# A change to a kernel

A Trainium2 kernel in Tile. Each change is traced through the code before it is run; then its result is given, and at the end why.

## The reference

~~~python
import numpy as np
import jax
import jax.numpy as jnp
def _softmax(x, axis=-1):
    return jax.nn.softmax(x, axis=axis)
def _gelu(x):
    return jax.nn.gelu(x, approximate=True)
def _silu(x):
    return jax.nn.silu(x)
def _sigmoid(x):
    return jax.nn.sigmoid(x)
def _layernorm(x, axis=-1, eps=1e-05):
    m = jnp.mean(x, axis=axis, keepdims=True)
    v = jnp.var(x, axis=axis, keepdims=True)
    return (x - m) / jnp.sqrt(v + eps)
def _scatter_add(tgt, idx, src, axis=0):
    return tgt.at[idx].add(src)
def _segment_sum(src, seg, n):
    return jax.ops.segment_sum(src, seg, n)
kernel_name = 'mk_gnn_resnorm_d1_gnn_r16_4ca5b6'
def setup_inputs(seed: int=0):
    np.random.seed(seed)
    _w = jnp.asarray
    def _rec_inputs():
        import jax
        import jax.numpy as jnp
        _gk = jax.random.key(seed)
        x = -0.0002221 + 1 * jax.random.normal(jax.random.fold_in(_gk, 1), (3125, 768), jnp.float32)
        _s = jax.random.randint(jax.random.fold_in(_gk, 2), (25000,), 0, 3125, jnp.int32)
        _d = jax.random.randint(jax.random.fold_in(_gk, 3), (25000,), 0, 3125, jnp.int32)
        _loop = jnp.arange(3125, dtype=jnp.int32)
        src = jnp.concatenate([_s, _d, _loop])
        dst = jnp.concatenate([_d, _s, _loop])
        _o = jnp.argsort(dst, stable=True)
        src = src[_o]
        dst = dst[_o]
        edge_type_3 = jax.random.randint(jax.random.fold_in(_gk, 12), (53125,), 0, 3, jnp.int32)
        return (x, src, dst, edge_type_3)
    x, src, dst, edge_type_3 = _rec_inputs()
    def _L0_gnn_setup():
        import jax, jax.numpy as jnp
        import numpy as np
        NEG_SLOPE = 0.2
        EPS = 1e-16
        N_NODES = 2048
        N_EDGES = 10000
        DIM = 768
        HEADS1 = 4
        OUT1 = DIM // HEADS1
        HEADS2 = 1
        OUT2 = DIM
        N_REL = 3
        def rgat_conv(x, W, q, k, b, src, dst, etype, heads, out_ch, n_nodes):
            xr = jnp.einsum('nd,rdf->rnf', x, W)
            oi = xr[etype, dst]
            oj = xr[etype, src]
            qi = oi @ q
            kj = oj @ k
            alpha = jax.nn.leaky_relu(qi + kj, NEG_SLOPE)
            m = jax.ops.segment_max(alpha, dst, num_segments=n_nodes)
            e = jnp.exp(alpha - m[dst])
            z = jax.ops.segment_sum(e, dst, num_segments=n_nodes)
            a = e / (z[dst] + EPS)
            msg = (a[:, :, None] * oj.reshape(-1, heads, out_ch)).reshape(-1, heads * out_ch)
            out = jax.ops.segment_sum(msg, dst, num_segments=n_nodes)
            return out + b
        key = jax.random.key(seed)
        ks = jax.random.split(key, 12)
        s = 0.02
        return {'x': jax.random.normal(ks[0], (N_NODES, DIM), dtype=jnp.float32), 'edge_index': jax.random.randint(ks[1], (2, N_EDGES), 0, N_NODES, dtype=jnp.int64), 'edge_type': jax.random.randint(ks[2], (N_EDGES,), 0, N_REL, dtype=jnp.int64), 'W1': jax.random.normal(ks[3], (N_REL, DIM, HEADS1 * OUT1), dtype=jnp.float32) * s, 'q1': jax.random.normal(ks[4], (HEADS1 * OUT1, HEADS1), dtype=jnp.float32) * s, 'k1': jax.random.normal(ks[5], (HEADS1 * OUT1, HEADS1), dtype=jnp.float32) * s, 'b1': jnp.zeros((HEADS1 * OUT1,), dtype=jnp.float32), 'W2': jax.random.normal(ks[6], (N_REL, DIM, HEADS2 * OUT2), dtype=jnp.float32) * s, 'q2': jax.random.normal(ks[7], (HEADS2 * OUT2, HEADS2), dtype=jnp.float32) * s, 'k2': jax.random.normal(ks[8], (HEADS2 * OUT2, HEADS2), dtype=jnp.float32) * s, 'b2': jnp.zeros((HEADS2 * OUT2,), dtype=jnp.float32)}
    _L0_gnn_all = _L0_gnn_setup()
    _L0_gnn_in = {k: v for k, v in _L0_gnn_all.items() if k in ('W1', 'q1', 'k1', 'b1', 'W2', 'q2', 'k2', 'b2')}
    del _L0_gnn_all
    return {'x': x, 'src': src, 'dst': dst, 'edge_type_3': edge_type_3, 'L0_gnn_W1': _L0_gnn_in['W1'], 'L0_gnn_q1': _L0_gnn_in['q1'], 'L0_gnn_k1': _L0_gnn_in['k1'], 'L0_gnn_b1': _L0_gnn_in['b1'], 'L0_gnn_W2': _L0_gnn_in['W2'], 'L0_gnn_q2': _L0_gnn_in['q2'], 'L0_gnn_k2': _L0_gnn_in['k2'], 'L0_gnn_b2': _L0_gnn_in['b2']}
def reference(x, src, dst, edge_type_3, L0_gnn_W1, L0_gnn_q1, L0_gnn_k1, L0_gnn_b1, L0_gnn_W2, L0_gnn_q2, L0_gnn_k2, L0_gnn_b2):
    import jax
    import jax.numpy as jnp
    def _L0_gnn_ref(x, edge_index, edge_type, W1, q1, k1, b1, W2, q2, k2, b2):
        import jax, jax.numpy as jnp
        import numpy as np
        NEG_SLOPE = 0.2
        EPS = 1e-16
        N_NODES = 2048
        N_EDGES = 10000
        DIM = 768
        HEADS1 = 4
        OUT1 = DIM // HEADS1
        HEADS2 = 1
        OUT2 = DIM
        N_REL = 3
        def rgat_conv(x, W, q, k, b, src, dst, etype, heads, out_ch, n_nodes):
            xr = jnp.einsum('nd,rdf->rnf', x, W)
            oi = xr[etype, dst]
            oj = xr[etype, src]
            qi = oi @ q
            kj = oj @ k
            alpha = jax.nn.leaky_relu(qi + kj, NEG_SLOPE)
            m = jax.ops.segment_max(alpha, dst, num_segments=n_nodes)
            e = jnp.exp(alpha - m[dst])
            z = jax.ops.segment_sum(e, dst, num_segments=n_nodes)
            a = e / (z[dst] + EPS)
            msg = (a[:, :, None] * oj.reshape(-1, heads, out_ch)).reshape(-1, heads * out_ch)
            out = jax.ops.segment_sum(msg, dst, num_segments=n_nodes)
            return out + b
        src, dst = (edge_index[0], edge_index[1])
        n = x.shape[0]
        h = rgat_conv(x, W1, q1, k1, b1, src, dst, edge_type, HEADS1, OUT1, n)
        h = jax.nn.elu(h)
        out = rgat_conv(h, W2, q2, k2, b2, src, dst, edge_type, HEADS2, OUT2, n)
        return out
    edge_index = jnp.stack([src, dst])
    x = _layernorm(x + _L0_gnn_ref(x, edge_index, edge_type_3, L0_gnn_W1, L0_gnn_q1, L0_gnn_k1, L0_gnn_b1, L0_gnn_W2, L0_gnn_q2, L0_gnn_k2, L0_gnn_b2), axis=-1)
    return x
_drawn_inputs = setup_inputs
def setup_inputs(seed=0):
    import zlib
    import numpy as np
    out = dict(_drawn_inputs(seed))
    spreads = {'L0_gnn_b1': (0.0, 0.1), 'L0_gnn_b2': (0.0, 0.1)}
    factors = {'L0_gnn_W1': 2.93, 'L0_gnn_q1': 8.0, 'L0_gnn_k1': 8.0, 'L0_gnn_q2': 8.0, 'L0_gnn_k2': 8.0}
    for name, (base, spread) in spreads.items():
        noise = np.random.default_rng([zlib.crc32(name.encode()), seed]).standard_normal(out[name].shape)
        drawn = base * np.exp(spread * noise) if base else spread * noise
        out[name] = jnp.asarray(drawn.astype(out[name].dtype))
    for name, factor in factors.items():
        out[name] = (out[name] * factor).astype(out[name].dtype)
    return out
~~~

## The kernel

This version passes the check below. Parts that the changes do not touch are left out, as marked.

~~~python
from contextlib import ExitStack
import concourse.bass as bass
import concourse.tile as tile
from concourse import mybir
from concourse._compat import with_exitstack
from concourse.masks import make_identity
F32 = mybir.dt.float32
F32R = mybir.dt.float32r
F16 = mybir.dt.float16
BF = mybir.dt.bfloat16
I32 = mybir.dt.int32
AF = mybir.ActivationFunctionType
ALU = mybir.AluOpType
AX = mybir.AxisListType
ENG = mybir.EngineType
PSUM = bass.MemoryType.PSUM
DRAM = bass.MemoryType.DRAM
P = 128
# ... lines 19 to 21 left out
BIG = float(2**100)
NOWHERE = 1 << 13
# ... lines 24 to 35 stand in the diff
    ctx: ExitStack,
    tc: tile.TileContext,
    x: bass.AP,
    src: bass.AP,
# ... lines 40 to 43 left out
):
    nc = tc.nc
    N, D = x.shape
    R = layers[0]["W"].shape[0]
    E = src.shape[0]
    NB = (N + P - 1) // P
    NP = NB * P
    DT = D // P
    HALF = D // 2
    l1, l2 = layers
    H1 = l1["H"]
    F1 = D // H1
    EP = 125
    ET = E // EP
    assert EP * ET == E and D % P == 0 and H1 == 4 and l2["H"] == 1 and R == 3
    RW = D + 4
# ... lines 60 to 77 stand in the diff
    row = keep.tile([P, P], F32, name="frow")
    G.iota(row, pattern=[[1, P]], base=0, channel_multiplier=0, allow_small_or_imprecise_dtypes=True)
    col = keep.tile([P, 1], F32, name="fcol")
    G.iota(col, pattern=[[0, 1]], base=0, channel_multiplier=1, allow_small_or_imprecise_dtypes=True)
# ... lines 82 to 95 stand in the diff
        c = work.tile(shape, F32, name="c3", bufs=2)
        V.tensor_copy(to[0], q)
        V.tensor_sub(c, q, to[0])
        V.tensor_copy(to[1], c)
        c2 = work.tile(shape, F32, name="c3", bufs=2)
        V.tensor_sub(c2, c, to[1])
        V.tensor_copy(to[2], c2)
    class Buffers:
# ... lines 104 to 117 left out
        def go(self):
            while self.waiting and self.spare:
                key = self.waiting.pop(0)
# ... lines 121 to 129 left out
    def prepare(work, bank, wide, half):
        def tile_(dt):
            return work.tile([EP, ET], dt, name="e", bufs=6)
# ... lines 133 to 140 stand in the diff
        V.memset(pad[:, 0:3], 8192.0 * BIG)
        V.memset(pad[:, 3], -BIG)
        V.memset(front, -BIG)
        V.memset(padb, 0.0)
        ones = work.tile([EP, 1], F32, name="ones")
        V.memset(ones, 1.0)
        yield
        def store(to, t):
            G.dma_start(to[FRONT:FRONT + E].rearrange("(p t) -> p t", p=EP), t)
        dB = tile_(F32)
        V.tensor_scalar(dB, di, BIG, None, op0=ALU.mult)
        store(ed_d[1], dB)
# ... lines 153 to 187 stand in the diff
        store(ed_d[3], df)
# ... lines 189 to 208 stand in the diff
        for i in range(DT // 2):
            pt = psum.tile([P, 2, 2 * P], F32, name=f"pt{i}", bufs=2)
# ... lines 211 to 215 left out
    def split_parts(work, pts, w, name="t"):
# ... lines 217 to 281 left out
    def nodes_kq(buf, pre, work, psum, bank, wk, kqs, wH, wL, qq, more, edges_ready):
# ... lines 283 to 318 left out
        def first(i):
# ... lines 320 to 354 left out
        for m in range(1, NCH + 2):
            if m >= NCH:
                place(m - 2, prod.pop(m - 2))
            elif m > 1:
                got[m] = turn(m)
# ... lines 360 to 371 stand in the diff
        if b in first_rows:
            i = rfirst[:, first_rows[b]]
# ... lines 374 to 382 stand in the diff
    a_st = {}
    xs = {}
# ... lines 385 to 397 stand in the diff
        if n < P:
            V.memset(xs[b], 0.0)
        nc.sync.dma_start(xs[b][:n], x[b * P:b * P + n, :])
    def second_weights(r, wH, wL):
        i = slice(r * DT, (r + 1) * DT)
        w = w2_d[r * DT * P:(r + 1) * DT * P, :].rearrange("(i p) (s c f) -> p s i c f", p=P, s=2, c=2)
        for c in range(2):
            for s, o in ((0, wH), (1, wL)):
                nc.scalar.dma_start(o.bitcast(F32)[:, i, c * HW:c * HW + HALF], w[:, s, :, c])
                yield
        V.tensor_copy(wH[:, i, HALF:HW], wkq2[:, i])
        V.tensor_sub(wL[:, i, HALF:HW], wkq2[:, i], wH[:, i, HALF:HW].bitcast(F32))
# ... lines 410 to 416 stand in the diff
            V.memset(t.rearrange("p (h f) -> p h f", h=H1)[:, :, F1:CW], 1.0)
        st = a_st
        def a_window(b):
            s = st[b]
            s["f"] = work.tile([H1 * SL, 3 * P + 1], F32, name="w", bufs=2)
            nc.sync.dma_start(s["f"], at(ed_d, 3, -P - 1, [[P, SL], [0, H1], [1, 3 * P + 1]], start(b, regs)))
# ... lines 423 to 443 stand in the diff
                            op=ALU.is_equal)
        def a_q2(b):
# ... lines 446 to 466 stand in the diff
            s = st[b]
            a = work.tile([P, SL, H1], F32, name="a", bufs=2)
            V.tensor_add(a, s["qe"], kts[b % 3])
            s["al"] = als[b % 2]
            V.scalar_tensor_tensor(s["al"][:, 1:SL + 1, :], a, NEG_SLOPE, a, op0=ALU.mult, op1=ALU.max)
        def a_max(b):
            s = st[b]
            pa = psum.tile([P, 512], F32, name="pa", bufs=1)
# ... lines 475 to 478 left out
        def a_scan(b):
            s = st[b]
            pa, f = s["pa"], s["f"]
            F, B = (share[i][:H1 * SL, b % 2 * HW:b % 2 * HW + n] for i, n in ((7, 3 * P), (8, 2 * P)))
# ... lines 483 to 485 left out
            s["e"] = work.tile([H1 * SL, P], F32, name="e", bufs=2)
            V.tensor_sub(s["e"], pa[:H1 * SL, P:2 * P], B[:, :P])
# ... lines 488 to 498 stand in the diff
        spare = {NB - 2: dict(name="kq2", bufs=1), NB - 1: dict(name="w2hl", bufs=1)}
        def d_turn(b):
            xr = xs.pop(b)
# ... lines 502 to 527 left out
        def d_row(b, r, c):
            po = st.pop(("po", b, r, c))
            if c == 0:
                n_rows.append(b)
            o = rows[len(n_rows) % 3]
            to = o.rearrange("p (h f) -> p h f", h=H1)[:, 2 * c:2 * c + 2, :F1]
            S.copy(to, po[:, :HALF].rearrange("p (h f) -> p h f", h=2))
# ... lines 535 to 540 stand in the diff
            if i == 0:
                for s, name in ((0, "k"), (1, "q")):
                    nc.sync.dma_start(kq2[:, s, :], l2[name].rearrange("f h -> h f").to_broadcast([P, D]))
            r, t = divmod(i, DT)
            w2[i] = share[3][:, :D]
            nc.sync.dma_start(w2[i], l2["W"][r, t * P:(t + 1) * P, :])
        def w_split(i):
# ... lines 548 to 551 left out
            for s in range(2):
                j = work.tile([P, D], BF, name="w2j", bufs=1)
# ... lines 554 to 572 stand in the diff
        def a_loads(b):
            a_load(pre, b)
        def a_loads2(b):
            a_load2(work, b)
        def x_next(b):
            x_load(pre, b)
        GB = NB - 4
# ... lines 580 to 594 stand in the diff
        for n in range(max(ev) + 1):
            for f, b in ev.get(n, ()):
                f(b)
            b, i = divmod(n, 6)
# ... lines 599 to 622 left out
    def phase2(work, psum, wH, wL):
# ... lines 624 to 626 left out
        gs = share
        NG = len(gs)
        rows = [work.tile([P, RW], F32, name=f"r2_{i}", bufs=1) for i in range(3)]
        for t in rows:
            V.memset(t[:, D + 2:D + 3], 1.0)
# ... lines 632 to 643 stand in the diff
        def whole(k):
            return k < 8 and k % 2 == 1
        def high(k):
            b, j = slot(k)
# ... lines 648 to 662 left out
        def low(k):
# ... lines 664 to 738 left out
        def d_row(b, r, c):
# ... lines 740 to 742 left out
            o = s["o"] = rows[(b * R + r) % 3] if c == 0 else s["o"]
            S.copy(o[:, c * HW:c * HW + wd], po[:, :wd])
            if c == 0:
                if r == 0:
# ... lines 747 to 772 stand in the diff
            when(e + 2 + SL, d_q, b)
        for k in range(max(ev) + 1):
            if k < NK:
# ... lines 776 to 787 left out
            for f, a in ev.get(k, []):
                f(*a)
            if k == NK + LAG:
# ... lines 791 to 814 stand in the diff
            s["f"] = work.tile([SL, 3 * P + 1], F32, name="f", bufs=2)
            nc.sync.dma_start(s["f"], at(ed_d, 3, -P - 1, [[P, SL], [1, 3 * P + 1]], r0))
            s["d"] = work.tile([1, CAP], BF, name="d", bufs=2)
            nc.sync.dma_start(s["d"], at(dr_d, 0, 0, [[CAP, 1], [1, CAP]], r0))
        def a_spread(b, i):
            s = blk[b]
            if i == 0:
                s["sT"] = work.tile([P, CAP], BF, name="sT", bufs=1)
# ... lines 823 to 826 left out
        def a_spread2(b, i):
            s = blk[b]
            bc, n = s["bc", i]
# ... lines 830 to 836 stand in the diff
                            op=ALU.is_equal)
        def a_q2(b):
            s = blk[b]
            nq = R * 3
            pq = s["pq"] = psum.tile([P, 512], F32, name="pq", bufs=1)
# ... lines 842 to 844 left out
        def a_q3(b):
            s = blk[b]
            oh = s["oh"]
            V.tensor_mul(oh, oh, s["pq"][:, :SL * R * 3].rearrange("p (j k) -> p j k", j=SL))
            s["qe"] = work.tile([P, SL], F32, name="qe", bufs=2)
            V.tensor_reduce(s["qe"], oh, AX.X, ALU.add)
# ... lines 851 to 859 stand in the diff
            pa = blk[b]["pa"] = psum.tile([P, 512], F32, name="pa", bufs=1)
            for c in range(3):
                T.transpose(pa[:SL, c * P:(c + 1) * P], als[b % 2][:, c:c + SL], ident)
        def a_scan(b):
            s = blk[b]
            pa, f = s["pa"], s["f"]
            F = work.tile([SL, 3 * P], F32, name="F", bufs=1)
# ... lines 867 to 875 left out
        def a_back(b):
            s = blk[b]
            T.transpose(s["pa"][:, 3 * P:3 * P + SL], s["e"], ident[:SL, :SL])
        def a_put(b):
# ... lines 880 to 883 left out
            V.tensor_scalar(s["np"], s["pa"][:, 3 * P:3 * P + SL], -1.0, None, op0=ALU.mult)
        def whole(k):
            return k % 3 == 0 if late(k) else k * WHOLE[0] % WHOLE[1] < WHOLE[0]
# ... lines 887 to 894 stand in the diff
                S.activation(sel, row, AF.Abs, bias=dl[:, b, j:j + 1], scale=-1.0)
                S.activation(sel, sel, AF.Relu, bias=p, scale=blk[b]["np"][:, j:j + 1])
# ... lines 897 to 901 left out
            (G if late(k) else V).tensor_scalar(sel, row, dl[:, b, j:j + 1], None, op0=ALU.is_equal)
            st[k] = [sel, H]
# ... lines 904 to 916 stand in the diff
            acc = blk[b]["acc"]
            for i, a in enumerate(parts):
# ... lines 919 to 943 left out
        def e_low(b):
            s = blk[b]
            sd = s["sd"]
            V.reciprocal(sd, sd)
            s["low"] = work.tile([P, 1], F32, name="low", bufs=2)
# ... lines 949 to 970 stand in the diff
                when(e + LAG + 20, x_load3, b + len(xbs))
            for d, f in ((1, e_y), (2, e_n), (5, e_sd), (6, e_low), (8, e_out)):
                when(e + LAG + d, f, b)
# ... lines 974 to 984 left out
    with tc.manual_schedule():
        with tc.tile_pool(name="share", bufs=1) as pool:
            share = [pool.tile([P, RW], F32, name=f"share{i}") for i in range(9)]
            two = pall.rearrange("p b j h -> p (b j h)")
            xbs = [t[:, :D] for t in share] + [two[:, i * D:(i + 1) * D] for i in range(2)]
            with tc.tile_pool(name="wbuf", bufs=1) as wbuf:
                wH = wbuf.tile([P, R * DT, D + 2], F32R, name="wH")
                wL = wbuf.tile([P, R * DT, D + 2], F32R, name="wL")
                with tc.tile_pool(name="pre", bufs=1) as pre:
                    qq = pre.tile([P, NB, H1, R], F32, name="qq")
                    with tc.tile_pool(name="work0", bufs=1) as work, tc.tile_pool(
                        name="psum0", bufs=1, space=PSUM
                    ) as psum:
                        bank = psum.tile([P, 512], F32, name="bank")
                        bits = prepare(work, bank, share[8], share[6].bitcast(BF))
                        def more(n):
                            for _ in range(n):
                                next(bits, None)
                        buf = Buffers()
                        more(1)
# ... lines 1005 to 1012 stand in the diff
                    with tc.tile_pool(name="work1", bufs=1) as work, tc.tile_pool(
                        name="psum1", bufs=1, space=PSUM
                    ) as psum:
                        phase1(pre, work, psum, wH, wL, qq)
                with tc.tile_pool(name="work2", bufs=1) as work, tc.tile_pool(name="psum2", bufs=1, space=PSUM) as psum:
                    phase2(work, psum, wH, wL)
            with tc.tile_pool(name="work3", bufs=1) as work, tc.tile_pool(name="psum3", bufs=1, space=PSUM) as psum:
                phase3(work, psum)
    return nc.values_load(flag, min_val=0, max_val=1 << 24)
# ... lines 1022 to 1031 left out
):
    nc = tc.nc
    N, D = x.shape
    R = layers[0]["W"].shape[0]
    E = src.shape[0]
    NB = (N + P - 1) // P
    NP = NB * P
    DT = D // P
    HALF = D // 2
    EP = 125
    ET = E // EP
    assert EP * ET == E and D % P == 0
    NS = (E + NB * P) // P + 1
# ... lines 1045 to 1047 left out
    dram = ctx.enter_context(tc.tile_pool(name="dram", bufs=1, space=DRAM))
    const = ctx.enter_context(tc.tile_pool(name="const", bufs=1))
    wpool = ctx.enter_context(tc.tile_pool(name="wpool", bufs=1))
    ident = const.tile([P, P], F32, name="ident")
# ... lines 1052 to 1057 left out
    col = const.tile([P, 1], F32, name="col")
    nc.gpsimd.iota(col, pattern=[[0, 1]], base=0, channel_multiplier=1,
                   allow_small_or_imprecise_dtypes=True)
    rec = const.tile([P, NS, 4], I32, name="rec")
    dl = const.tile([P, NS], F32, name="dl")
    first = const.tile([P, NS], F32, name="first")
# ... lines 1064 to 1094 left out
    def table_rows(ly, work):
        H = ly["H"]
        F = D // H
        rows = [work.tile([P, D + 2 * H], F32, name=f"row{i}", bufs=1) for i in range(3)]
# ... lines 1099 to 1101 left out
    def dense(ly, block, w, rows, tab, qtab, work, psum, before=None):
        H = ly["H"]
        F = D // H
        CW = HALF + H
        RW = D + 2 * H
        HC = max(H // 2, 1)
        n_rows = 0
        ahead = []
        for b in range(NB):
# ... lines 1111 to 1121 left out
            for r in range(R):
                o = rows[n_rows % 3]
                n_rows += 1
                for c in range(2):
# ... lines 1126 to 1129 left out
                    if H == 1:
                        to, feats = o[:, c * HALF:(c + 1) * HALF], po[:, :HALF]
                    else:
                        to = o[:, c * HC * (F + 1):(c + 1) * HC * (F + 1)].rearrange(
# ... lines 1134 to 1143 left out
    def count_edges(prep):
# ... lines 1145 to 1154 left out
        blk = prep.tile([EP, ET], I32, name="blk")
        nc.vector.tensor_single_scalar(blk, dsti, 7, op=ALU.logical_shift_right)
# ... lines 1157 to 1161 left out
        oh = prep.tile([EP, NB, ET], BF, name="oh")
# ... lines 1163 to 1172 left out
        cnt = prep.tile([EP, NB], F16, name="cnt")
# ... lines 1174 to 1176 left out
        ones = prep.tile([EP, P], F16, name="ones")
# ... lines 1178 to 1180 left out
        pc = psum.tile([P, 2, 64], F32, name="pc", bufs=1)
# ... lines 1182 to 1192 left out
        base = prep.tile([EP, NB], F32, name="base")
# ... lines 1194 to 1199 left out
        pi = prep.tile([EP, ET], I32, name="pi")
# ... lines 1201 to 1204 left out
        nc.vector.tensor_single_scalar(hi, pi, 7, op=ALU.logical_shift_right)
        to = prep.tile([EP, ET], I32, name="to")
        nc.vector.scalar_tensor_tensor(to, lo, float(NS), hi, op0=ALU.mult, op1=ALU.add)
# ... lines 1208 to 1220 left out
        last = prep.tile([P, NS], F32, name="last")
# ... lines 1222 to 1231 left out
        nc.vector.scalar_tensor_tensor(last, sb, float(P), last, op0=ALU.mult, op1=ALU.add)
        nc.vector.tensor_scalar(dest, last, col, None, op0=ALU.add)
        return scattered
    def read_slots(prep, psum, scattered):
        i = nc.gpsimd.dma_start(rec, rec_d.rearrange("(p k) c -> p k c", k=NS))
        whole = mybir.DependencyInfo(mybir.DependencyClass.Sync, mybir.DependencyReason.DATA)
        for j in scattered:
            tc.add_manual_dep(i.ins, j.name, whole, reason="every record is in place")
# ... lines 1240 to 1245 left out
            dr = prep.tile([P, P], BF, name="dr", bufs=2)
# ... lines 1247 to 1250 left out
    def edges(ly, tab, qtab, agg, work, psum):
        H = ly["H"]
        F = D // H
        RW = D + 2 * H
        AW = D + H if H > 1 else RW
# ... lines 1256 to 1260 left out
        st = {}
# ... lines 1262 to 1275 left out
            sT = work.tile([P, P], F32, name="sT", bufs=6)
# ... lines 1277 to 1284 left out
            pa = psum.tile([P, H, P], F32, name="pa", bufs=2)
# ... lines 1286 to 1294 left out
            nc.vector.tensor_reduce(tm, s["pa"], AX.X, ALU.max)
# ... lines 1296 to 1307 left out
            nc.tensor.matmul(pm, s["sT"], s["m"], start=True, stop=True)
# ... lines 1309 to 1351 left out
        def store(k):
            i = nc.gpsimd.indirect_dma_start(out=agg, out_offset=_index(dest[:, k:k + 1]), in_=st.pop(k)["acc"],
                                             in_offset=None, bounds_check=NP - 1, oob_is_err=False)
            if k < NS - stages[-1][1]:
                tc.declare_no_dep(i.ins, group=ly["name"], reason="each block is stored once")
            tc.add_to_no_dep_group(ly["name"], i.ins)
# ... lines 1358 to 1383 left out
        RW = D + 2 * ly["H"]
# ... lines 1385 to 1388 left out
    tab2, qtab2, agg2 = tables(2, l2)
# ... lines 1390 to 1418 left out
            low = work.tile([P, D], F32, name="low", bufs=2)
# ... lines 1420 to 1450 left out
            low = work.tile([P, 1], F32, name="low")
# ... lines 1452 to 1484 left out
~~~

## The check

Each version is built for the chip and then run in the instruction-level simulator with its race detector on. The run must end, and the outputs must be finite and agree with the reference within bounds. A version can fail by a data race, a semaphore race, a deadlock, NaN or inf, wrong values, a read of memory that it has not written, or a refusal by the build. The simulator fills memory that was never written with NaN and refuses most reads of bytes that still belong to an earlier tile. Tile gives a tile its slot at its first write; tiles of one tag take their slots in the order in which the code first writes them, while other ready work may be reordered; a deadlock over slots is found when the kernel is built.

## Change 1, to the kernel above

~~~diff
--- before.py
+++ after.py
@@ -24,12 +24,11 @@
 GRP = 8
 def _index(ap):
     return bass.IndirectOffsetOnAxis(ap=ap, axis=0)
-SL = 18
+SL = 17
 CAP = SL * P
-SLL = 9
+SLF = 14
 FRONT = 256
-BACK = CAP + 256
-PART = 6
+BACK = CAP + P + 256
 WHOLE = (13, 25)
 @with_exitstack
 def kernel_body(
@@ -60,18 +59,19 @@
     HW = RW // 2
     CW = F1 + 1
     LL = FRONT + E + BACK
-    NK = (NB - 1) * SL + SLL
+    NK = (NB - 1) * SL + SLF
     V, S, G, T = nc.vector, nc.scalar, nc.gpsimd, nc.tensor
     OOB = float(1 << 20)
     dram = ctx.enter_context(tc.tile_pool(name="fdram", bufs=1, space=DRAM))
     keep = ctx.enter_context(tc.tile_pool(name="keep", bufs=1))
-    first_rows = {0: 0, 1: 1, 2: 2, NB - 1: 3}
+    first_rows = {0: 0, 1: 1, 2: 2}
     ed_d = dram.tile([4, LL], F32, name="ed_d")
     dr_d = dram.tile([1, LL], BF, name="dr_d")
     tab1 = dram.tile([NP * R, RW], F32, name="ftab1")
-    tab2 = dram.tile([NP * R, RW], F32, name="ftab2")
+    tab2 = dram.tile([(N + P) * R, RW], F32, name="ftab2")
     kt1 = dram.tile([NP * R, 4], F32, name="kt1")
-    xb_d = dram.tile([NP, D], F32, name="xb_d")
+    xb_d = dram.tile([NP + P, D], F32, name="xb_d")
+    q1_d = dram.tile([NP + P, H1 * R * 3], BF, name="q1_d")
     w2_d = dram.tile([R * DT * P, 2 * D], F32, name="w2_d")
     ident = keep.tile([P, P], F32, name="fident")
     make_identity(nc, ident)
@@ -82,14 +82,22 @@
     rel3 = keep.tile([P, R, 3], F32, name="rel3")
     for r in range(R):
         V.memset(rel3[:, r, :], float(r))
-    starts = keep.tile([1, 32], I32, name="starts")
+    starts = keep.tile([1, 3, 32], I32, name="starts")
+    V.memset(starts, 0)
+    n_all = keep.tile([P, NB + 1], F32, name="n_all")
+    V.memset(n_all, 0.0)
+    s_all = keep.tile([P, NB + 1], F32, name="s_all")
+    V.memset(s_all, 0.0)
+    cols = keep.tile([P, NB + 1], F32, name="cols")
+    V.tensor_copy(cols[:, 0:1], col)
+    bad = keep.tile([1, 2], F32, name="bad")
+    oidx = keep.tile([P, 1], I32, name="oidx")
     flag = keep.tile([1, 1], I32, name="flag")
     ridx = keep.tile([P, NB, SL], I32, name="ridx")
     rfirst = keep.tile([P, len(first_rows), SL], I32, name="rfirst")
-    dl = keep.tile([P, NB, SL], F32, name="fdl")
+    dl = keep.tile([P, NB, SL + 1], F32, name="fdl")
     rel = keep.tile([P, NB, SL], F32, name="rel")
     pall = keep.tile([P, NB, SL, H1], F32, name="pall")
-    q1s = keep.tile([P, NB, H1, R, 3], BF, name="q1s")
     q2s = keep.tile([P, NB, R, 3], BF, name="q2s")
     wkq2 = keep.tile([P, R * DT, 2], F32, name="wkq2")
     def split3(to, q, work, shape):
@@ -133,8 +141,7 @@
         di, si, ti = tile_(I32), tile_(I32), tile_(I32)
         for t, a in ((di, dst), (si, src), (ti, etype)):
             nc.scalar.dma_start(t, a.rearrange("(p t) -> p t", p=EP))
-        cnt = work.tile([EP, 32], F32, name="cnt")
-        V.memset(cnt, 0.0)
+        cnt = work.tile([EP, 2], F32, name="cnt")
         pad = work.tile([P, 4, BACK // P], F32, name="pad")
         padb = work.tile([P, BACK // P], BF, name="padb")
         front = work.tile([P, 4, FRONT // P], F32, name="front")
@@ -153,35 +160,36 @@
         for a, lo_, n in ((front, 0, FRONT), (pad, FRONT + E, BACK)):
             G.dma_start(ed_d[:, lo_:lo_ + n].rearrange("r (p k) -> p r k", p=P), a)
             G.dma_start(dr_d[0, lo_:lo_ + n].rearrange("(p k) -> p k", p=P), padb[:, :n // P])
-        blk = tile_(I32)
-        V.tensor_single_scalar(blk, di, 7, op=ALU.logical_shift_right)
-        bb, junk, dr = (half[:EP, i * ET:(i + 1) * ET] for i in range(3))
-        V.tensor_copy(bb, blk)
-        for b in range(NB + 1):
-            V.tensor_scalar(junk, bb, float(b), 0.0, op0=ALU.is_lt, op1=ALU.add, accum_out=cnt[:, b:b + 1])
-            yield
-            if b == 10:
-                win = wide[:EP, :ET + P]
-                c = ed_d[1:2, FRONT:FRONT + 1]
-                G.dma_start(win, bass.AP(tensor=c.tensor, offset=c.offset, ap=[[ET, EP], [1, ET + P]]))
-                rx = tile_(F32)
-                V.scalar_tensor_tensor(rx, si, float(R), ti, op0=ALU.mult, op1=ALU.add)
-                store(ed_d[0], rx)
-                yield
-                tf = tile_(F32)
-                V.tensor_copy(tf, ti)
-                store(ed_d[2], tf)
-                yield
-                V.tensor_single_scalar(di, di, P - 1, op=ALU.bitwise_and)
-                V.tensor_copy(dr, di)
-                store(dr_d[0], dr)
-                yield
+        yield
+        yield
+        rx = tile_(F32)
+        V.scalar_tensor_tensor(rx, si, float(R), ti, op0=ALU.mult, op1=ALU.add)
+        store(ed_d[0], rx)
+        yield
+        win = wide[:EP, :ET + P]
+        c = ed_d[1:2, FRONT:FRONT + 1]
+        G.dma_start(win, bass.AP(tensor=c.tensor, offset=c.offset, ap=[[ET, EP], [1, ET + P]]))
+        yield
+        tf = tile_(F32)
+        V.tensor_copy(tf, ti)
+        store(ed_d[2], tf)
+        yield
+        yield
+        dr = half[:EP, :ET]
+        V.tensor_single_scalar(di, di, P - 1, op=ALU.bitwise_and)
+        V.tensor_copy(dr, di)
+        store(dr_d[0], dr)
+        yield
+        yield
+        yield
         junk = tile_(F32)
         V.tensor_tensor(junk, dB, win[:, 1:ET + 1], op=ALU.is_gt)
-        V.tensor_reduce(cnt[:, 30:31], junk, AX.X, ALU.add)
+        V.tensor_reduce(cnt[:, 0:1], junk, AX.X, ALU.add)
+        yield
         yield
         V.tensor_tensor(junk, dB, win[:, P:ET + P], op=ALU.is_equal)
-        V.tensor_reduce(cnt[:, 31:32], junk, AX.X, ALU.add)
+        V.tensor_reduce(cnt[:, 1:2], junk, AX.X, ALU.add)
+        yield
         yield
         df = tile_(F32)
         V.tensor_sub(df, dB, win[:, 1:ET + 1])
@@ -189,20 +197,8 @@
         yield
         yield
         pc = bank[:, :2 * P]
-        T.matmul(pc[:1, :32], ones, cnt, start=True, stop=True)
-        cf = work.tile([1, 32], F32, name="cf")
-        V.tensor_copy(cf, pc[:1, :32])
-        V.tensor_copy(starts, cf)
-        yield
-        big = work.tile([1, 32], F32, name="big")
-        V.tensor_sub(big[:, :NB], cf[:, 1:NB + 1], cf[:, 0:NB])
-        V.tensor_scalar(big[:, :NB - 1], big[:, :NB - 1], float(CAP), None, op0=ALU.is_gt)
-        V.tensor_scalar(big[:, NB - 1:NB], big[:, NB - 1:NB], float(SLL * P), None, op0=ALU.is_gt)
-        V.tensor_copy(big[:, 30:32], cf[:, 30:32])
-        V.memset(big[:, NB:30], 0.0)
-        tot = work.tile([1, 1], F32, name="tot")
-        V.tensor_reduce(tot, big, AX.X, ALU.add)
-        V.tensor_copy(flag, tot)
+        T.matmul(pc[:1, :2], ones, cnt, start=True, stop=True)
+        V.tensor_copy(bad, pc[:1, :2])
         yield
     def transposes(psum, blocks):
         pts = []
@@ -360,12 +356,18 @@
             fill(fills[m])
             if 0 <= m - 1 < NCH:
                 prod[m - 1] = product(m - 1, got[m - 1])
-            more(3)
+            more(1)
             if m == NCH - 3:
                 edges_ready()
                 x_load(pre, 1)
         yield
-    ends = {min((b + 1) * SL, NK) - 1 for b in range(NB)}
+    def base(b):
+        return SLF + (b - 1) * SL if b else 0
+    def slots(b):
+        return SL if b else SLF
+    def slot(k):
+        return divmod(k - SLF + SL, SL) if k >= SLF else (0, k)
+    ends = {base(b) + slots(b) - 1 for b in range(NB)}
     regs = {}
     def gather_rows(to, tab, b, j):
         i = ridx[:, b]
@@ -374,9 +376,15 @@
         G.indirect_dma_start(out=to, out_offset=None, in_=tab, in_offset=_index(i[:, j:j + 1]),
                              bounds_check=NP * R - 1, oob_is_err=False)
     def start(b, into):
+        if b == 0:
+            return 0
         if b not in into:
-            into[b] = nc.sync.value_load(starts[0:1, b:b + 1], min_val=0, max_val=E)
+            into[b] = nc.sync.value_load(starts[0:1, 0, b:b + 1], min_val=0, max_val=E)
         return into[b]
+    def nodes(b, t):
+        if b == 0:
+            return t[0:P]
+        return t[bass.ds(nc.sync.value_load(starts[0:1, 1, b:b + 1], min_val=0, max_val=N), P)]
     def at(t, rw, off, ap, s):
         c = t[rw:rw + 1, bass.ds(s + (FRONT + off), 1)]
         return bass.AP(tensor=c.tensor, offset=c.offset, ap=ap)
@@ -385,13 +393,15 @@
     def a_load(pre, b):
         s = a_st[b] = {}
         r0 = start(b, regs)
-        s["T"] = pre.tile([3 * SL, P], F32, name="T", bufs=2)
-        nc.sync.dma_start(s["T"], at(ed_d, 0, 0, [[LL, 3], [P, SL], [1, P]], r0))
+        s["T"] = pre.tile([3 * (SL + 1), P], F32, name="T", bufs=2)
+        nc.sync.dma_start(s["T"], at(ed_d, 0, 0, [[LL, 3], [P, SL + 1], [1, P]], r0))
     def a_load2(work, b):
         s = a_st[b]
         r0 = start(b, regs)
         s["sT"] = work.tile([P, CAP], BF, name="sT", bufs=2)
         nc.sync.dma_start(s["sT"], at(dr_d, 0, 0, [[0, P], [1, CAP]], r0))
+        s["q"] = work.tile([P, H1 * R * 3], BF, name="q1", bufs=2)
+        nc.sync.dma_start(s["q"], nodes(b, q1_d))
     def x_load(pre, b):
         n = min(P, N - b * P)
         xs[b] = pre.tile([P, D], F32, name="xr", bufs=1)
@@ -410,7 +420,7 @@
     def phase1(pre, work, psum, wH, wL, qq):
         kts = [work.tile([P, SL, H1], F32, name=f"kt{i}", bufs=1) for i in range(3)]
         als = [work.tile([P, SL + 2, H1], F32, name=f"al{i}", bufs=1) for i in range(2)]
-        for t in als:
+        for t in als + kts:
             V.memset(t, 0.0)
         rows = share[:3]
         for t in rows:
@@ -423,21 +433,59 @@
         def a_index(b):
             s = st[b]
             pT = s["pi"] = psum.tile([P, 512], F32, name="pT", bufs=1)
-            T.transpose(pT[:, :3 * SL], s["T"], ident[:3 * SL, :3 * SL])
+            n = 3 * (SL + 1)
+            T.transpose(pT[:, :n], s["T"], ident[:n, :n])
         def a_index2(b):
             pT = st[b]["pi"]
-            V.tensor_scalar(dl[:, b, :], pT[:, SL:2 * SL], 1.0 / BIG, -float(P * b), op0=ALU.mult, op1=ALU.add)
+            c = SL + 1
+            V.tensor_scalar(dl[:, b, :], pT[:, c:2 * c], 1.0 / BIG, n_all[:, b:b + 1], op0=ALU.mult,
+                            op1=ALU.subtract)
             inv = work.tile([P, SL], F32, name="inv", bufs=2)
-            V.tensor_scalar(inv, dl[:, b, :], float(P), OOB, op0=ALU.is_ge, op1=ALU.mult)
+            V.tensor_scalar(inv, dl[:, b, :SL], float(P), OOB, op0=ALU.is_ge, op1=ALU.mult)
             V.tensor_add(ridx[:, b, :], pT[:, 0:SL], inv)
             if b in first_rows:
                 V.tensor_scalar(rfirst[:, first_rows[b], :], ridx[:, b, :], NP * R - 1, None, op0=ALU.min)
-            V.tensor_copy(rel[:, b, :], pT[:, 2 * SL:3 * SL])
+            V.tensor_copy(rel[:, b, :], pT[:, 2 * c:2 * c + SL])
+            s = st[b]
+            s["lim"] = work.tile([P, 1], F32, name="lim", bufs=2)
+            V.tensor_scalar(s["lim"], n_all[:, b:b + 1], float(P), float(N), op0=ALU.add, op1=ALU.min)
+        def a_next(b):
+            s = st[b]
+            pT = s["pi"]
+            T.matmul(pT[:, 64:65], ident[0:1, 0:1].to_broadcast([1, P]), dl[0:1, b, slots(b):slots(b) + 1],
+                     start=True, stop=True)
+            n, m = (n_all[:, b + c:b + c + 1] for c in (0, 1))
+            V.tensor_scalar(m, pT[:, 64:65], n, s["lim"], op0=ALU.add, op1=ALU.min)
+            own = work.tile([P, 1], F32, name="own", bufs=2)
+            V.tensor_sub(own, m, n)
+            s["cnt"] = work.tile([P, 1], F32, name="cnt", bufs=2)
+            junk = work.tile([P, SL], F32, name="inv", bufs=2)
+            V.tensor_scalar(junk, dl[:, b, :SL], own, 0.0, op0=ALU.is_lt, op1=ALU.add, accum_out=s["cnt"])
+        def a_next2(b):
+            s = st[b]
+            pT = s["pi"]
+            T.matmul(pT[:, 66:67], rel3[:, 1, 0:1].to_broadcast([P, P]), s["cnt"], start=True, stop=True)
+            c, m = (slice(b + i, b + i + 1) for i in (0, 1))
+            V.tensor_scalar(s_all[:, m], pT[:, 66:67], s_all[:, c], float(E), op0=ALU.add, op1=ALU.min)
+            V.tensor_copy(starts[0:1, 0, m], s_all[0:1, m])
+            V.tensor_copy(starts[0:1, 1, m], n_all[0:1, m])
+            low = work.tile([P, 1], I32, name="low", bufs=2)
+            V.tensor_scalar(low, n_all[:, m], col, None, op0=ALU.add)
+            V.tensor_single_scalar(low, low, P - 1, op=ALU.bitwise_and)
+            V.tensor_copy(cols[:, m], low)
+        def a_last():
+            V.tensor_scalar(oidx, n_all[:, NB - 1:NB], col, None, op0=ALU.add)
+            V.tensor_scalar(starts[0:1, 2, :NB], n_all[0:1, :NB], float(N - P), None, op0=ALU.min)
+            more = work.tile([1, 2], F32, name="more", bufs=1)
+            V.tensor_single_scalar(more[:, 0:1], n_all[0:1, NB:NB + 1], float(N), op=ALU.is_lt)
+            V.tensor_single_scalar(more[:, 1:2], n_all[0:1, NB - 2:NB - 1], float(N - P), op=ALU.is_gt)
+            V.tensor_add(bad, bad, more)
+            V.tensor_add(flag, bad[:, 0:1], bad[:, 1:2])
         def a_gather(b, j):
             gather_rows(kts[b % 3][:, j, :], kt1, b, j)
         def a_q(b):
             s = st[b]
-            V.tensor_scalar(s["sT"], s["sT"], col, None, op0=ALU.is_equal)
+            V.tensor_scalar(s["sT"], s["sT"], cols[:, b:b + 1], None, op0=ALU.is_equal)
             s["oh"] = work.tile([P, SL, R * 3], F32, name="oh", bufs=2)
             V.tensor_tensor(s["oh"], rel[:, b, :, None].to_broadcast([P, SL, R * 3]),
                             rel3.rearrange("p r s -> p (r s)")[:, None, :].to_broadcast([P, SL, R * 3]),
@@ -446,21 +494,22 @@
             s = st[b]
             pq = psum.tile([P, 2, 512], F32, name="pq", bufs=1)
             nq = H1 * R * 3
-            hs = SL // 2
+            hs = (SL + 1) // 2
             for j in range(SL):
                 T.matmul(pq[:, j // hs, (j % hs) * nq:(j % hs + 1) * nq], s["sT"][:, j * P:(j + 1) * P],
-                         q1s[:, b].rearrange("p h r s -> p (h r s)"), start=True, stop=True)
+                         s["q"], start=True, stop=True)
             s["pq"] = pq
         def a_q3(b):
             s = st[b]
             pq = s["pq"]
             nq = H1 * R * 3
-            hs = SL // 2
+            hs = (SL + 1) // 2
             tq = work.tile([P, SL, H1, R * 3], F32, name="tq", bufs=1)
             for c in range(2):
-                V.tensor_tensor(tq[:, c * hs:(c + 1) * hs],
-                                pq[:, c, :hs * nq].rearrange("p (j h k) -> p j h k", j=hs, h=H1),
-                                s["oh"][:, c * hs:(c + 1) * hs, None, :].to_broadcast([P, hs, H1, R * 3]), op=ALU.mult)
+                n = min(hs, SL - c * hs)
+                V.tensor_tensor(tq[:, c * hs:c * hs + n],
+                                pq[:, c, :n * nq].rearrange("p (j h k) -> p j h k", j=n, h=H1),
+                                s["oh"][:, c * hs:c * hs + n, None, :].to_broadcast([P, n, H1, R * 3]), op=ALU.mult)
             s["qe"] = work.tile([P, SL, H1], F32, name="qe", bufs=2)
             V.tensor_reduce(s["qe"], tq, AX.X, ALU.add)
         def a_alpha(b):
@@ -488,11 +537,9 @@
             S.activation(s["e"], s["e"], AF.Exp)
         def a_back(b):
             s = st[b]
-            pT = s["pT"] = psum.tile([P, 512], F32, name="pT", bufs=1)
-            T.transpose(pT[:, :H1 * SL], s["e"], ident[:H1 * SL, :H1 * SL])
+            T.transpose(s["pa"][:, 3 * P:3 * P + H1 * SL], s["e"], ident[:H1 * SL, :H1 * SL])
         def a_put(b):
-            pT = st.pop(b)["pT"]
-            V.tensor_copy(pall[:, b].rearrange("p j h -> p (j h)"), pT[:, :H1 * SL])
+            V.tensor_copy(pall[:, b].rearrange("p j h -> p (j h)"), st.pop(b)["pa"][:, 3 * P:3 * P + H1 * SL])
         xt = {}
         b2r = share[5][:, :D]
         nc.sync.dma_start(b2r, l2["b"][None, :].to_broadcast([P, D]))
@@ -535,6 +582,8 @@
             if c == 1:
                 nc.sync.dma_start(
                     tab1[b * P * R:(b + 1) * P * R, :].rearrange("(p r) f -> p r f", r=R)[:, r, :], o)
+                if b == 1:
+                    nc.sync.dma_start(tab2[N * R:, :].rearrange("(p r) f -> p r f", r=R)[:, r, :], o)
         w2 = {}
         kq2 = work.tile([P, 2, D], F32, name="kq2", bufs=1)
         def w_load(i):
@@ -554,19 +603,22 @@
                 V.scalar_tensor_tensor(j, w, 1.0, kq2[:, s, :], op0=ALU.mult, op1=ALU.mult,
                                        accum_out=wkq2[:, i, s:s + 1])
             nc.sync.dma_start(w2_d[i * P:(i + 1) * P, :].rearrange("p (s f) -> p s f", s=2), hl.bitcast(F32))
-        def slots(b):
-            return SLL if b == NB - 1 else SL
         a_index(0)
         a_index2(0)
-        for j in range(SL):
+        for j in range(SLF):
             a_gather(0, j)
-        for b in range(2):
-            a_load2(work, b)
+        a_next(0)
+        a_next2(0)
+        a_load(pre, 1)
+        q1s = work.tile([P, NB, H1 * R, 3], BF, name="q1s", bufs=1)
+        split3([q1s[:, :, :, i] for i in range(3)], qq.rearrange("p b h r -> p b (h r)"), work, [P, NB, H1 * R])
+        nc.sync.dma_start(q1_d[:NP, :].rearrange("(b p) k -> p b k", p=P), q1s.rearrange("p b k s -> p b (k s)"))
+        nc.sync.dma_start(q1_d[NP:, :], als[0].rearrange("p j h -> p (j h)")[:, :H1 * R * 3 // 2].bitcast(BF))
         d_turn(1)
         d_split(1)
         x_load(pre, 2)
-        to = [q1s.rearrange("p b h r s -> p b (h r) s")[:, :, :, i] for i in range(3)]
-        split3(to, qq.rearrange("p b h r -> p b (h r)"), work, [P, NB, H1 * R])
+        for b in range(2):
+            a_load2(work, b)
         def a_gathers(b):
             for j in range(slots(b)):
                 a_gather(b, j)
@@ -580,15 +632,18 @@
         groups = [(b, r, c) for b in range(1, GB) for r in range(R) for c in range(2)]
         groups += [(b, r, c) for r in range(R) for b in range(GB, NB) for c in range(2)]
         ev = {}
-        steps = ((-9, a_loads), (-9, a_loads2), (-6, a_index), (-5, a_index2), (-5, a_gathers), (1, a_q), (2, a_q2),
+        chain = ((-6, a_index), (-6, a_index2), (-5, a_gathers), (-5, a_next), (-4, a_next2))
+        for b in range(1, NB):
+            for d, f in chain:
+                ev.setdefault(6 * b + d + (b == 1), []).append((f, b))
+        steps = ((-10, a_loads), (-9, a_loads2), (1, a_q), (2, a_q2),
                  (2, a_window), (3, a_q3), (4, a_alpha), (5, a_max), (6, a_scan), (7, a_back), (8, a_put))
-        last = ((-14, a_loads), (-9, a_loads2), (-9, a_index), (-8, a_index2), (-8, a_gathers), (-4, a_q), (-3, a_q2),
-                (-3, a_window), (-2, a_q3), (-1, a_alpha), (0, a_max), (1, a_scan), (2, a_back), (3, a_put))
-        for b in [*reversed(range(NB - 1)), NB - 1]:
-            for d, f in steps if b < NB - 1 else last:
-                d += 2 * (d >= 4 and b < 8)
+        for b in reversed(range(NB)):
+            for d, f in steps:
+                d += 2 * (d >= 4 and b < 8) + (b == 2 and d == -10)
                 if 6 * b + d >= 0:
                     ev.setdefault(6 * b + d, []).append((f, b))
+        ev[6 * NB - 10].append((lambda b: a_last(), 0))
         for b in range(2, GB + 1):
             for d, f, o in ((-8, d_turn, 0), (-7, d_split, 0), (-7, x_next, 1)):
                 ev.setdefault(6 * b + d, []).append((f, b + o))
@@ -632,12 +687,8 @@
             V.memset(t[:, D + 3:], 0.0)
         st = {}
         blk = {}
-        order = [NB - 1, *range(NB - 1)]
-        ends2 = {SLL + i * SL - 1 for i in range(NB)}
-        def slot(k):
-            if k < SLL:
-                return NB - 1, k
-            return divmod(k - SLL, SL)
+        order = range(NB)
+        ends2 = ends
         def gather(k):
             b, j = slot(k)
             gather_rows(gs[k % NG], tab1, b, j)
@@ -747,26 +798,25 @@
                     s["q"] = work.tile([P, R], F32, name="q2", bufs=2)
                 V.tensor_copy(s["q"][:, r:r + 1], po[:, HALF + 1:HW])
             else:
-                nc.sync.dma_start(
-                    tab2[b * P * R:(b + 1) * P * R, :].rearrange("(p r) f -> p r f", r=R)[:, r, :], o)
+                nc.sync.dma_start(nodes(b, tab2.rearrange("(n r) f -> n r f", r=R))[:, r, :], o)
         def d_q(b):
             split3([q2s[:, b, :, i] for i in range(3)], blk[b]["q"], work, [P, R])
         ev = {}
         def when(k, f, *a):
             ev.setdefault(k, []).append((f, a))
         LAG = 8
-        first = SLL + LAG - 1
+        first = SLF + LAG - 1
         for d, f in ((0, e_h), (1, e_t), (1, e_s), (1, e_s2)):
             when(first + d, f, order[0])
         for i, b in enumerate(order):
-            e = SLL + i * SL + LAG
+            e = SLF + i * SL + LAG
             if i > 0:
                 for d, f in ((0, e_y), (1, e_x), (2, e_h), (3, e_t), (4, e_s), (4, e_s2)):
                     when(e + d, f, b)
             e += 6
-            for m in range(SL):
+            for m in range(6 * R):
                 rc = divmod(m // 3, 2)
-                k = e + m if i else first + 2 + m * (SL + 5) // SL
+                k = e + m * SL // (6 * R) if i else first + 2 + m * (SL + 6) // (6 * R)
                 when(k, d_part, b, *rc, m % 3)
                 if m % 3 == 2:
                     when(k + 1, d_row, b, *rc)
@@ -791,24 +841,25 @@
                 for b in range(len(xbs)):
                     x_load3(b)
     def x_load3(b):
-        nc.sync.dma_start(xbs[b % len(xbs)], xb_d[b * P:(b + 1) * P, :])
+        nc.sync.dma_start(xbs[b % len(xbs)], nodes(b, xb_d))
     def phase3(work, psum):
         for i in range(2):
             xbs.append(work.tile([P, D], F32, name=f"xb3_{i}", bufs=1))
             x_load3(len(xbs) - 1)
-        NT = 6
-        PS = SL // PART
-        gs = [work.tile([P, PART, RW], F32, name=f"G{i}", bufs=1) for i in range(NT)]
+        NG = 36
+        gs = work.tile([P, NG, RW], F32, name="G", bufs=1)
         als = [work.tile([P, SL + 2], F32, name=f"al2_{i}", bufs=1) for i in range(2)]
         for t in als:
             V.memset(t, 0.0)
         blk = {}
         st = {}
+        whole_dep = mybir.DependencyInfo(mybir.DependencyClass.Sync, mybir.DependencyReason.DATA)
+        stored = []
         one = work.tile([1, P], BF, name="one", bufs=1)
         V.memset(one, 1.0)
         def gather(k):
-            b, j = divmod(k, SL)
-            gather_rows(gs[k // PART % NT][:, k % PART, :], tab2, b, j)
+            b, j = slot(k)
+            gather_rows(gs[:, k % NG, :], tab2, b, j)
         def a_load(b):
             s = blk[b] = {}
             r0 = start(b, regs)
@@ -830,7 +881,7 @@
             S.copy(s["sT"][:, 4 * i * P:4 * i * P + n], bc[:, :n])
         def a_q(b):
             s = blk[b]
-            V.tensor_scalar(s["sT"], s["sT"], col, None, op0=ALU.is_equal)
+            V.tensor_scalar(s["sT"], s["sT"], cols[:, b:b + 1], None, op0=ALU.is_equal)
             s["oh"] = work.tile([P, SL, R * 3], F32, name="oh", bufs=2)
             V.tensor_tensor(s["oh"], rel[:, b, :, None].to_broadcast([P, SL, R * 3]),
                             rel3.rearrange("p r s -> p (r s)")[:, None, :].to_broadcast([P, SL, R * 3]),
@@ -851,9 +902,14 @@
         def a_alpha(b):
             s = blk[b]
             a = work.tile([P, SL], F32, name="a", bufs=2)
-            for i in range(PS):
-                k = b * PS + i
-                V.tensor_add(a[:, i * PART:(i + 1) * PART], s["qe"][:, i * PART:(i + 1) * PART], gs[k % NT][:, :, HALF])
+            i = 0
+            while i < slots(b):
+                c = (base(b) + i) % NG
+                n = min(slots(b) - i, NG - c)
+                V.tensor_add(a[:, i:i + n], s["qe"][:, i:i + n], gs[:, c:c + n, HALF])
+                i += n
+            if i < SL:
+                V.tensor_copy(a[:, i:], s["qe"][:, i:])
             al = als[b % 2]
             V.scalar_tensor_tensor(al[:, 1:SL + 1], a, NEG_SLOPE, a, op0=ALU.mult, op1=ALU.max)
         def a_turn(b):
@@ -887,8 +943,8 @@
         def late(k):
             return k >= NK - SL
         def high(k):
-            b, j = divmod(k, SL)
-            g = gs[k // PART % NT][:, k % PART, :]
+            b, j = slot(k)
+            g = gs[:, k % NG, :]
             p = blk[b]["p"][:, j:j + 1]
             if whole(k):
                 sel = work.tile([P, P], F32, name="selp", bufs=4)
@@ -904,13 +960,13 @@
         def low(k):
             if whole(k):
                 return
-            b, j = divmod(k, SL)
-            g = gs[k // PART % NT][:, k % PART, :]
+            b, j = slot(k)
+            g = gs[:, k % NG, :]
             L = work.tile([P, RW], F32R, name="L", bufs=3)
             V.scalar_tensor_tensor(L, g, blk[b]["p"][:, j:j + 1], st[k][1].bitcast(F32), op0=ALU.mult, op1=ALU.subtract)
             st[k].append(L)
         def sums(k):
-            b, j = divmod(k, SL)
+            b, j = slot(k)
             sel, *parts = st.pop(k)
             if j == 0:
                 blk[b]["acc"] = psum.tile([P, 2, 512], F32, name="acc", bufs=2)
@@ -949,22 +1005,31 @@
             V.scalar_tensor_tensor(s["low"], s["mv"][:, 0:1], -1.0, sd, op0=ALU.mult, op1=ALU.mult)
         def e_out(b):
             s = blk[b]
-            n = min(P, N - b * P)
             y = s["y"]
             S.activation(y, y, AF.Identity, bias=s["low"], scale=s["sd"])
-            nc.sync.dma_start(out[b * P:b * P + n, :], y[:n])
+            if b == NB - 1:
+                i = G.indirect_dma_start(out=out, out_offset=_index(oidx), in_=y, in_offset=None, bounds_check=N - 1,
+                                         oob_is_err=False)
+            elif b == 0:
+                i = nc.sync.dma_start(out[0:P, :], y)
+            else:
+                n = nc.sync.value_load(starts[0:1, 2, b:b + 1], min_val=0, max_val=N - P)
+                i = nc.sync.dma_start(out[bass.ds(n, P), :], y)
+            if b > 0:
+                tc.add_manual_dep(i.ins, stored[-1].name, whole_dep, reason="the next group's rows go over this one's")
+            stored.append(i.ins)
         ev = {}
         def when(k, f, *a):
             ev.setdefault(k, []).append((f, a))
         LAG = SL + 11
         for b in range(NB):
-            when(max(b * SL - 12, 0), a_load, b)
+            when(max(base(b) - 12, 0), a_load, b)
             for i in range(5):
-                when(max(b * SL - 4, 2) + 2 * i, a_spread, b, i)
-                when(max(b * SL - 4, 2) + 1 + 2 * i, a_spread2, b, i)
+                when(max(base(b) - 4, 2) + 2 * i, a_spread, b, i)
+                when(max(base(b) - 4, 2) + 1 + 2 * i, a_spread2, b, i)
             for d, f in ((10, a_q), (11, a_q2), (12, a_q3)):
-                when(max(b * SL - 4, 2) + d, f, b)
-            e = min((b + 1) * SL, NK)
+                when(max(base(b) - 4, 2) + d, f, b)
+            e = base(b) + slots(b)
             for d, f in ((2, a_alpha), (3, a_turn), (4, a_scan), (5, a_exp), (6, a_back), (7, a_put)):
                 when(e + d, f, b)
             if b + len(xbs) < NB:
@@ -1005,8 +1070,7 @@
                         wk, kqs = (work.tile([P, DT, P], F32R, name=n) for n in ("wk", "kqs"))
                         def edges_ready():
                             more(100)
-                            for b in range(2):
-                                a_load(pre, b)
+                            a_load(pre, 0)
                         turns = nodes_kq(buf, pre, work, psum, bank, wk, kqs, wH, wL, qq, more, edges_ready)
                         weights_kq(buf, work, psum, bank, wk, kqs, wH, wL, next(turns), more)
                         next(turns)
~~~

### Trace

1. Hunks in diff order.
- Constants: SL 18 to 17, CAP 2176, SLF 14 for group 0, BACK 2560, PART and SLL removed.
- Tables: `tab2` [(N+P)*R], `xb_d` and new `q1_d` with NP+P rows, `first_rows` {0,1,2}.
- keep: `starts` [1,3,32], `n_all`, `s_all`, `cols`, `bad`, `oidx`; `dl` gains a column; `q1s` leaves keep.
- prepare: no per-block counts; `cnt` is [EP,2], result in `bad`.
- Helpers `base`, `slots`, `slot`, `nodes`; dynamic starts.
- Phase 1: loads of SL+1 chunks, `a_next`, `a_next2`, `a_last`, q from DRAM, `pq` split 9+8, `a_back` into `pa`, tail of `tab2`, new event offsets.
- Phase 2: natural order, dynamic `tab2` stores.
- Phase 3: one `G` tile of 36 slots, dynamic output stores with manual dependencies, events by `base(b)`.

2. Sizes. N=3125, NB=25, NP=3200. `a_load` reads 18*128=2304 elements from FRONT+r0; with r0=E the end is within BACK=2560. BACK//P=20 and FRONT//P=2 are whole. `T` has 54 partitions, and the transpose fills `pT[:, :54]`. NK=24*17+14=422.

3. Is the greedy grouping exact? `dl[0:1, b, slots(b)]` is the first edge beyond capacity relative to n. `a_next` sets the next start to min(dl+n, n+128, N). Self loops give every node an edge and dst is sorted, so this counts whole nodes. `cnt` counts dl < own over 17 columns; for group 0 the three extra columns hold no dl < own. `a_next2` sums it with a matmul of ones, at most 2176, exact in fp32. So s and n advance together.

4. Does it cover N, or is the flag raised? Mean degree is 17, so group 0 holds about 105 nodes. A 17-slot group averages slightly under 127 (capacity 2176, spread about 45 edges, capped at 128). The sum is about 105+24*126.7=3145, above 3125. Start 23 is near 2892, below N-P=2997. Either way `more` sends an uncovered case into `flag`.

5. PSUM in the chain: columns 64 and 66 of `pT` are written by matmuls with start=True after `a_index2` read 0:54. By the Trainium skill's page on PSUM, `first_mm` clears bits, not data, so column data remains. The matmul reads `dl`, which the vector read of `pT` produced. K=1 operands start at partition 0; pointer scalars are fp32. Legal.

6. Is the one-hot right after a shifted start? `dr_d` holds dst & 127, and `cols[:, m]` holds (n+p)&127. A window of 128 nodes has distinct residues, and row p of `s["q"]` is node n+p. They match. Layout of `q1s` is (h r) s, the order `rel3` expects. `q1_d` rows 0..3199 come from `q1s`, the rest from zeroed `als[0]`; 18 floats bitcast give 36 BF. Written in full before `a_load2`.

7. First contents of gather targets. `kts` are now memset, since group 0 gathers 14 of 17. In phase 3 slots 0..35 belong to b=0 (14), b=1 (17) and b=2 (5), all in `first_rows`. The clamp aims at row 9599 of `tab2`; phase 1 writes rows 9375..9758 with `tab2[N*R:, :]`, so it is written even when group 24 ends near node 3147. `xb_d` reads end near 3147 as well, inside the 3200 rows the blocks supply; the store itself is left out.

8. Phase 1 events. `a_loads(b)` at 6b-10 needs `a_next2(b-1)`, also at 6b-10; chain entries are appended first. For b=2 the chain step falls at 3, and the load is moved to 3. `sT` with bufs=2: b=2 loads at 3, `a_q2(0)` is at 2; b=3 at 9, `a_q2(1)` at 8. `a_last` at 140 follows `a_next2(24)` in the same list. `pa` of b=7 is put at 52, and b=8 takes it at 53; columns 384..451 fit the bank.

9. `pq`: hs=9, 9*36=324 columns per bank, second half 8 slots, `n=min(9,8)`. `tq` is filled for all 17.

10. Phase 2. In steady state d_part runs to e+16 and the next `e_s` is at e+15, the same one-step relation as 17 and 16 before. For group 0, parts run 23..44 and `e_s(1)` is at 43, also one step. The last row is at 45, ahead of group 1's first part at 45 by append order; `d_q(0)` is at 47.

11. Rows above own. Group b writes 128 rows, of which the tail is partial; group b+1 rewrites them. `tab2` is a tile accessed dynamically, so Tile orders its writes. For `out`, `add_manual_dep(i.ins, stored[-1].name, whole_dep, ...)` chains each store to its predecessor with a Sync edge; the last is indirect with N-1 as bound. The Trainium skill's DMA page says only the completion semaphore orders two DMAs, and the Sync edge supplies that wait.

12. Phase 3 `G`. Group 2 has base 31: 5 columns at 31..35, then 12 at 0..11; `a_alpha` splits there. Lag is 28, below 36. `a_put` of a 17-slot group is at base+24, before base+28. `f` bufs=2: load(2) at 19, `a_scan(0)` at 18; load(3) at 36, `a_scan(1)` at 35.

13. Phase 3 `sT`, bufs=1: does group 1 take it too early? Group 0: spread2 at 3,5,7,9,11, `a_q` at 12, `a_q2` at 13. Group 1: base 14, start 10, so spread2(1,0) writes its `sT` at 11, before `a_q(0)` and `a_q2(0)` in code. The old start was 14, write at 15. This is a real crossing.

14. Does it close a cycle? On ScalarE, copy(0,4) is appended ahead of copy(1,0) at 11. Copy(1,0) waits for TensorE's `a_q2(0)`. VectorE `a_q(0)` needs only copy(0,4). TensorE has spread(1,1) at 12 before `a_q2(0)` at 13. With two `bc` banks it takes the bank freed by copy(0,4), then `a_q2(0)` runs and frees `sT`: a stall only. With one `bc` bank, spread(1,1) waits for copy(1,0): a cycle. The allocation of `bc` is left out; `acc` uses 4 banks, `pq` 1, `pa` 1, so two fit. A schedule forced into one global code order would also deadlock.

15. Weighing. Indices, coverage, first writes and overwrites close. The riskiest new access is the first write of group 1's `sT` in phase 3; the printed lines let it resolve across independent engine queues if `bc` has two banks, and show no certain cycle. The forecast is a pass, with a slot deadlock as the main alternative.

Verdict before the run: it passes the check (chance of passing: 60 in 100).

### Result

The version passed the check. It also gave the right result on a Trainium2 chip.

## Why change 1 passed

A near version produced NaN or inf:

~~~text
NonfiniteError: ftab2_63 has 24704 nan elements, 25% of the runs that the gather moves
~~~

From that version to this one:

~~~diff
--- before.py
+++ after.py
@@ -69,5 +69,5 @@
     dr_d = dram.tile([1, LL], BF, name="dr_d")
     tab1 = dram.tile([NP * R, RW], F32, name="ftab1")
-    tab2 = dram.tile([(NP + P) * R, RW], F32, name="ftab2")
+    tab2 = dram.tile([(N + P) * R, RW], F32, name="ftab2")
     kt1 = dram.tile([NP * R, 4], F32, name="kt1")
     xb_d = dram.tile([NP + P, D], F32, name="xb_d")
@@ -583,4 +583,6 @@
                 nc.sync.dma_start(
                     tab1[b * P * R:(b + 1) * P * R, :].rearrange("(p r) f -> p r f", r=R)[:, r, :], o)
+                if b == 1:
+                    nc.sync.dma_start(tab2[N * R:, :].rearrange("(p r) f -> p r f", r=R)[:, r, :], o)
         w2 = {}
         kq2 = work.tile([P, 2, D], F32, name="kq2", bufs=1)
@@ -612,4 +614,5 @@
         split3([q1s[:, :, :, i] for i in range(3)], qq.rearrange("p b h r -> p b (h r)"), work, [P, NB, H1 * R])
         nc.sync.dma_start(q1_d[:NP, :].rearrange("(b p) k -> p b k", p=P), q1s.rearrange("p b k s -> p b (k s)"))
+        nc.sync.dma_start(q1_d[NP:, :], als[0].rearrange("p j h -> p (j h)")[:, :H1 * R * 3 // 2].bitcast(BF))
         d_turn(1)
         d_split(1)
~~~

`rfirst` clamps every edge lane of groups 0 to 2 whose node lies 128 or more past the group's start to row NP*R-1 = 9599, so that their gathers fill the fresh `G` slots with finite rows. With dynamic starts, phase 2 stores `tab2` rows only up to the last group's start plus 128 nodes. Row 9599 is node 3199, and the last start stays below 3072, so phase 2 never writes it.

What keeps it right is `tab2[N * R:, :]`, stored in phase 1 when `b == 1`. It fills rows 9375 to 9758, all past the last real node, with finite `tab1` rows; phase 2 later overwrites only those that the last group's 128-node window reaches.

The near version lacked this store. Its message fits: 24704 = 32 × 772, and 32 of 128 gathered rows is 25%. Likely these are 32 clamped lanes of one slot in a group that reached its 128-node limit, all reading the unwritten row 9599.

The deciding rule comes from the check: memory never written is NaN, and the message reports it at the gather. Shrinking `tab2` to `(N + P) * R` lets these stores, one of 128 rows for each `r` and 384 rows in all, cover the whole tail. In the kernel before the change, fixed stores at `b * P * R` covered all NP*R rows.

The trace in hindsight. Step 7 decided it: it names the clamp to row 9599 and the store of rows 9375..9758 that makes the row finite. Steps 13 and 14 are right that group 1's first `sT` write moved to 11, ahead of `a_q2(0)` at 13. The pass settles that no slot deadlock follows. How many `bc` banks exist is left out, and the remark about one global code order is a guess. Step 4's coverage (about 3145 nodes) is an estimate. Step 7's `xb_d` claim rests partly on a left-out store.

To carry over. When fixed block stores become stores at computed starts, check that every clamp or padding index used by later gathers still points at a row that some store writes first.
